# A change to a kernel

A Trainium2 kernel in Tile for eight cores. Each change is traced through the code before it is run; then its result is given, and at the end why.

## The inputs

From the reference program:

~~~python
kernel_name = 'mk_conv_preact_d2_conv_nchw512_1294a0'
~~~

The reference program's inputs, by name, type and shape, before any split over the cores:

~~~text
x: bfloat16 [2, 512, 64, 64]
L0_conv_ln_w: bfloat16 [512]
L0_conv_ln_b: bfloat16 [512]
L0_conv_in_proj_w: bfloat16 [2048, 512]
L0_conv_conv_w: bfloat16 [1024, 4]
L0_conv_conv_b: bfloat16 [1024]
L0_conv_x_proj_w: bfloat16 [64, 1024]
L0_conv_dt_proj_w: bfloat16 [1024, 32]
L0_conv_dt_proj_b: bfloat16 [1024]
L0_conv_A_log: bfloat16 [1024, 16]
L0_conv_D_skip: bfloat16 [1024]
L0_conv_out_proj_w: bfloat16 [512, 1024]
L1_conv_m: bfloat16 [1024, 512]
~~~

## The kernel

This version passes the check below. Parts that the changes do not touch are left out, as marked.

~~~python
from concourse import bass, mybir
from concourse.mybir import AluOpType as ALU, ActivationFunctionType as AF
from concourse.kernels.custom_comms.operand import get_peer_info
from concourse.libnrt import PhysicalAddress, logical_to_physical_core_id
from concourse.kernels.custom_comms.mesh import tile_mesh_allgather_device, tile_mesh_alltoall_device
BF = mybir.dt.bfloat16
F32 = mybir.dt.float32
RG = [list(range(8))]
PSUM = bass.MemoryType.PSUM
NS = 16
LENS = [512, 1024, 1024, 1024, 512]
T0 = [sum(LENS[:i]) for i in range(len(LENS))]
NCH = len(LENS)
GROUPS = [(0, 64, 1), (64, 128, 3), (448, 64, 1)]
def core_at(logical):
    return PhysicalAddress.from_phys(logical_to_physical_core_id(logical, node_id_4=0, trn_type="TRN2"), node_id=0)
def input_shard_spec():
    q4 = ("core_b", "hbm")
    return {
        "L0_conv_conv_w": (q4, None),
        "L0_conv_conv_b": (q4,),
        "L0_conv_x_proj_w": (None, q4),
        "L0_conv_dt_proj_w": (q4, None),
        "L0_conv_dt_proj_b": (q4,),
        "L0_conv_A_log": (q4, None),
        "L0_conv_D_skip": (q4,),
    }
class K:
    def __init__(self, tc, ins, outs):
        self.tc, self.nc, self.ins, self.out = tc, tc.nc, ins, outs[0]
    def inv_sqrt(self, out, in_, bias):
        nc = self.nc
        nc.scalar.activation(out, in_, AF.Ln, bias=bias)
        nc.scalar.activation(out, out, AF.Exp, scale=-0.5)
    def consts(self, cp):
        nc = self.nc
        on = self.ones = cp.tile([128, 128], BF, name="ones")
        nc.vector.memset(on[:], 1.0)
        ident = self.ident = cp.tile([128, 128], BF, name="ident")
        nc.gpsimd.affine_select(ident[:], on[:], pattern=[[-1, 128]], compare_op=ALU.is_equal, fill=0.0, base=0, channel_multiplier=1)
        g0 = cp.tile([128, 128], F32, name="g0")
        grp = self.grp = cp.tile([128, 128], F32, name="grp")
# ... lines 43 to 47 left out
        self.epsc = cp.tile([128, 1], F32, name="epsc")
        nc.vector.memset(self.epsc[:], 1e-5)
        self.sel = cp.tile([128, 32], BF, name="sel")
        sf = cp.tile([128, 4, 32], BF, name="self")
# ... lines 52 to 57 left out
    def build(self):
        tc, nc, ins = self.tc, self.nc, self.ins
        pid_s = nc.sync.partition_id()
        bat_s = pid_s // 4
        q_s = pid_s % 4
        xv = ins["x"].rearrange("b (k p) h w -> (b k) p (h w)", p=128)
        cp = self.cp = self.enter(tc.tile_pool(name="const", bufs=1))
        self.keep = self.enter(tc.tile_pool(name="keep", bufs=1))
        self.dk = self.enter(tc.tile_pool(name="dk", bufs=1, space=bass.MemoryType.DRAM))
        with tc.tile_pool(name="main", bufs=1) as mp, tc.tile_pool(name="wk", bufs=2) as wk, \
             tc.tile_pool(name="scan", bufs=3) as sp, tc.tile_pool(name="dram", bufs=2, space=bass.MemoryType.DRAM) as dp, \
             tc.tile_pool(name="psb", bufs=2, space=PSUM) as psb, tc.tile_pool(name="psy", bufs=1, space=PSUM) as psy, \
             tc.tile_pool(name="psm", bufs=2, space=PSUM) as psm:
# ... lines 71 to 74 left out
            self.hcar = mp.tile([128, 2, NS], BF, name="hcar")
            self.xhalo = mp.tile([128, 2, 4], BF, name="xhalo")
            self.WoT = mp.tile([128, 8, 512], BF, name="WoT")
            self.x1 = self.keep.tile([128, 4, 2, 512], BF, name="x1")
            self.st2 = self.keep.tile([128, 4, 2, NCH, 6], F32, name="st2")
            self.mblk = self.keep.tile([128, 512], BF, name="mblk")
# ... lines 81 to 84 left out
    def vec(self, name, key, k):
        raw = self.cp.tile([128, k], BF, name=name + "_raw")
        with self.nc.allow_non_contiguous_dma("small vector"):
            self.nc.scalar.dma_start(out=raw[:], in_=self.ins[key][:].rearrange("(k p) -> p k", p=128))
        return raw
    def f32(self, raw, name):
        t = self.cp.tile(list(raw[:].shape), F32, name=name)
        self.nc.vector.tensor_copy(t[:], raw[:])
        return t
    def head(self):
        tc, nc, ins, cp, mp, wk, psm = self.tc, self.nc, self.ins, self.cp, self.mp, self.wk, self.psm
        bat_s, q_s, pid_s = self.bat_s, self.q_s, self.pid_s
        bat_v = nc.vector.partition_id() // 4
        nc.scalar.preload_act_table_set("natural_log_exp_and_others")
        xst = self.keep.tile([128, 4096], BF, name="xst", tag="X", bufs=2)
# ... lines 100 to 102 left out
        W = wk.tile([128, 4, 512], BF, name="W", tag="xr", bufs=2)
# ... lines 104 to 111 left out
        cw = cp.tile([128, 2, 4], BF, name="cw")
        nc.scalar.dma_start(out=cw[:], in_=ins["L0_conv_conv_w"].rearrange("(k p) w -> p k w", p=128))
        al = cp.tile([128, 2, NS], BF, name="al")
        nc.scalar.dma_start(out=al[:], in_=ins["L0_conv_A_log"].rearrange("(k p) n -> p k n", p=128))
        dtw = cp.tile([128, 2, 32], BF, name="dtw")
        nc.scalar.dma_start(out=dtw[:], in_=ins["L0_conv_dt_proj_w"].rearrange("(k p) r -> p k r", p=128))
        xpw = cp.tile([64, 256], BF, name="xpw")
        nc.scalar.dma_start(out=xpw[:], in_=ins["L0_conv_x_proj_w"][:])
        self.consts(cp)
        ident = self.ident
        nc.vector.memset(self.xhalo[:], 0.0)
        st = mp.tile([128, 8, 6], F32, name="st")
        for i in range(8):
            nc.vector.bn_stats(st[:, i], xst[:, i * 512:(i + 1) * 512])
        mv = mp.tile([128, 2], F32, name="mv")
        nc.vector.bn_aggr(mv[:], st[:])
        ms = mp.tile([128, 2], F32, name="ms")
        nc.vector.scalar_tensor_tensor(ms[:, 1:2], mv[:, 0:1], mv[:, 0:1], mv[:, 1:2], op0=ALU.mult, op1=ALU.add)
        nc.vector.tensor_copy(ms[:, 0:1], mv[:, 0:1])
        ms8 = mp.tile([128, 8, 2], F32, name="ms8")
        tile_mesh_allgather_device(tc, ms8[:], ms[:], "R p f -> S p R f", replica_groups=RG)
        lnw, lnb = self.f32(lnw_b, "lnw"), None
        convb = self.convb = self.f32(convb_b, "convb")
# ... lines 135 to 137 left out
        aneg = self.aneg = cp.tile([128, 2, NS], F32, name="aneg")
        nc.scalar.activation(aneg[:], al[:], AF.Exp)
        nc.vector.tensor_scalar(aneg[:], aneg[:], -1.0, None, op0=ALU.mult)
        X = self.X
        x2s = []
        for g in range(2):
            x2 = wk.tile([128, 2, 512], BF, name="x2", tag="x2", bufs=2)
            x2s.append(x2)
        WT = wk.tile([128, 4, 512], BF, name="WT", tag="xr", bufs=2)
        for k in range(4):
            tp3 = psm.tile([128, 512], BF, name="tp3", tag="mm")
# ... lines 149 to 153 left out
        diagw = self.diagw = cp.tile([128, 2, 4, 128], BF, name="diagw")
        diagD = self.diagD = cp.tile([128, 2, 128], BF, name="diagD")
        xpT = self.xpT = cp.tile([128, 2, 64], BF, name="xpT")
        tp = psm.tile([128, 2, 64], BF, name="tp", tag="mm")
# ... lines 158 to 160 left out
        dtw4 = cp.tile([128, 2, 4, 32], BF, name="dtw4")
        for k_ in range(4):
            nc.vector.tensor_copy(dtw4[:, :, k_], dtw[:])
        dtwT = self.dtwT = cp.tile([128, 256], BF, name="dtwT")
        tp2 = psm.tile([128, 256], BF, name="tp2", tag="mm")
# ... lines 166 to 168 left out
        dtw64 = self.dtw64 = cp.tile([64, 256], BF, name="dtw64")
        nc.vector.memset(dtw64[:], 0.0)
        nc.vector.tensor_copy(dtw64[0:32], dtwT[0:32])
        cst = self.cst = cp.tile([128, 4], F32, name="cst")
        cps = psm.tile([128, 4], F32, name="cps", tag="mm")
# ... lines 174 to 177 left out
        gps = psm.tile([128, 16], F32, name="gps", tag="mm")
        nc.tensor.matmul(gps[:], lhsT=self.grp[:], rhs=ms8[:].rearrange("p r f -> p (r f)"), start=True, stop=True)
        self.warm(10)
        gm = mp.tile([128, 4, 2], F32, name="gm")
        nc.vector.tensor_copy(gm[:].rearrange("p k f -> p (k f)"), gps[:, bass.ds(bat_v * 8, 8)])
        m_c = gm[:, :, 0]
        var = mp.tile([128, 4], F32, name="var")
        nc.vector.tensor_mul(var[:], m_c, m_c)
        nc.vector.tensor_sub(var[:], gm[:, :, 1], var[:])
        a_c = mp.tile([128, 4], F32, name="a_c")
        self.inv_sqrt(a_c[:], var[:], self.epsc[:])
        b_c = mp.tile([128, 4], F32, name="b_c")
        nc.vector.scalar_tensor_tensor(b_c[:], m_c, -1.0, a_c[:], op0=ALU.mult, op1=ALU.mult)
        LL = wk.tile([128, 3, 4, 128], BF, name="LL", tag="yr", bufs=1)
        L1, L2, L3 = LL[:, 0], LL[:, 1], LL[:, 2]
        sc = mp.tile([128, 4, 3], F32, name="sc")
# ... lines 194 to 199 left out
        bs = mp.tile([128, 2], F32, name="bs")
        b2 = mp.tile([128, 4], F32, name="b2")
# ... lines 202 to 204 left out
        onesf = mp.tile([128, 128], F32, name="onesf")
        nc.gpsimd.memset(onesf[:], 1.0 / 512)
        bps = psm.tile([128, 2], F32, name="bps", tag="mm")
# ... lines 208 to 210 left out
        B12 = self.B12 = mp.tile([128, 2], F32, name="B12")
        nc.vector.tensor_copy(B12[:, 0:1], bps[:, 0:1])
        nc.vector.tensor_scalar(B12[:, 1:2], bps[:, 1:2], 1e-5, None, op0=ALU.add)
        row = self.row = mp.tile([2, 2], F32, name="row")
# ... lines 215 to 222 left out
        T = LENS[0]
        xin = wk.tile([128, 2, T + 4], BF, name="xin", tag="xin", bufs=1)
        rb = wk.tile([128, T], BF, name="rb", tag="rb", bufs=2)
        R2 = wk.tile([2, T], BF, name="R2", tag="R2", bufs=1)
        nc.vector.tensor_copy(xin[:, :, 0:4], self.xhalo[:])
        Xs = self.keep.tile([128, 4, 1024], BF, name="Xs", tag="X", bufs=2)
        nc.sync.dma_start(out=Xs[:], in_=self.xv[bass.ds(bat_s * 4, 4), :, bass.ds(q_s * 1024, 1024)].rearrange("k p t -> p k t"))
        Wo = wk.tile([128, 4, 1024], BF, name="Wo", tag="Q8", bufs=1)
        nc.sync.dma_start(out=Wo[:], in_=ins["L0_conv_out_proj_w"].rearrange("(k p) j -> p k j", p=128))
        s1 = psm.tile([128, 512], F32, name="s1", tag="mm")
        s2 = psm.tile([128, 512], F32, name="s2", tag="mm")
# ... lines 234 to 239 left out
        mu = wk.tile([128, 512], F32, name="mu", tag="xr", bufs=2)
        nc.scalar.activation(mu[:], s1[:], AF.Square, bias=B12[:, 0:1])
        mr = wk.tile([2, 512], F32, name="mr", tag="du", bufs=2)
# ... lines 243 to 246 left out
        alw = mp.tile([128, 4], F32, name="alw")
        nc.vector.tensor_mul(alw[:], a_c[:], lnw[:])
        WP = self.WP = mp.tile([128, 4, 512], BF, name="WP")
        GL = mp.tile([128, 4, 2], BF, name="GL")
# ... lines 251 to 254 left out
        S1 = self.psb.tile([128, 1024], F32, name="S1", tag="b")
        S2 = self.psb.tile([128, 1024], F32, name="S2", tag="b")
        for h in range(2):
# ... lines 258 to 260 left out
            for k in range(4):
                nc.tensor.matmul(S2[:, hs], lhsT=L3[:, k], rhs=Xs[:, k, hs], start=(k == 0), stop=False)
        gp = psm.tile([2, 512], F32, name="gp", tag="mm")
        for k in range(4):
            nc.tensor.matmul(gp[:], lhsT=GL[:, k], rhs=WT[:, k], start=(k == 0), stop=(k == 3))
        G = self.G = mp.tile([2, 512], BF, name="G")
        nc.scalar.copy(G[:], gp[:])
        xr = wk.tile([128, 4, 512], BF, name="xr0", tag="xr", bufs=2)
        for g in range(2):
            nc.vector.tensor_tensor(xr[:, 2 * g:2 * g + 2], X[:, 2 * g:2 * g + 2], rb[:].unsqueeze(1).to_broadcast([128, 2, 512]), op=ALU.mult)
            if g == 0:
                nc.vector.tensor_tensor(R2[:], rb[0:2], mr[:], op=ALU.mult)
        def proj(j):
            pj = psm.tile([128, 512], F32, name="pj", tag="mm")
            for k in range(4):
                nc.tensor.matmul(pj[:], lhsT=WP[:, k, j * 128:(j + 1) * 128], rhs=xr[:, k], start=(k == 0), stop=False)
            nc.tensor.matmul(pj[:], lhsT=G[:, j * 128:(j + 1) * 128], rhs=R2[:], start=False, stop=True)
            return pj
        sz = wk.tile([128, 2, T], BF, name="sz", tag="sz", bufs=2)
        xs = wk.tile([128, 2, T], BF, name="xs", tag="xs", bufs=2)
        de = wk.tile([128, 2, T], BF, name="de", tag="de", bufs=2)
        duT = wk.tile([128, 4, 256], BF, name="duT", tag="duT", bufs=2)
        BT = wk.tile([128, 4, NS], BF, name="BT", tag="BT", bufs=2)
        cd = self.dp.tile([NS, T], BF, name="cd", tag="cd")
        self.chunks[0] = dict(de=de, duT=duT, BT=BT, cd=cd, xs=xs, sz=sz, dg={})
        pj = [proj(j) for j in range(2)]
# ... lines 287 to 291 left out
        for j in range(2):
            pc = psm.tile([128, 512], F32, name="pc", tag="mm")
# ... lines 294 to 296 left out
        pq = psm.tile([64, 512], F32, name="pq", tag="mm")
        for j in range(2):
            nc.tensor.matmul(pq[:], lhsT=xpT[:, j], rhs=xs[:, j], start=(j == 0), stop=(j == 1))
        Q = wk.tile([64, 512], BF, name="Q", tag="Q", bufs=2)
        nc.vector.tensor_copy(Q[:], pq[:])
        Q8 = self.keep.tile([64, 8, 512], BF, name="Q8a", tag="X", bufs=2)
        tile_mesh_allgather_device(tc, Q8[:], Q[:], "R p f -> S p R f", replica_groups=RG)
        for j in range(2):
            pz = proj(2 + j)
            nc.scalar.activation(sz[:, j], pz[:], AF.Silu, bias=cst[:, 2 + j:3 + j])
        nc.scalar.preload_act_table(AF.Softplus)
        for h in range(2):
            hs = slice(h * 512, h * 512 + 512)
            for g in range(2):
                x2 = wk.tile([128, 2, 512], BF, name="x2", tag="x2", bufs=2)
                nc.vector.tensor_tensor(x2[:], Xs[:, 2 * g:2 * g + 2, hs], Xs[:, 2 * g:2 * g + 2, hs], op=ALU.mult)
                for k in range(2):
                    nc.tensor.matmul(S2[:, hs], lhsT=L2[:, 2 * g + k], rhs=x2[:, k], start=False, stop=(g == 1 and k == 1))
        slot = lambda i: Q8[:, bass.ds(self.b4_p + i, 1), :].rearrange("p o t -> p (o t)")
        cpp = psm.tile([NS, 512], F32, name="cpp", tag="mm")
        for i in range(4):
            nc.tensor.matmul(cpp[:], lhsT=ident[0:64, 48:64], rhs=slot(i), start=(i == 0), stop=(i == 3))
        cs = wk.tile([NS, 512], BF, name="cs", tag="cs", bufs=2)
        nc.vector.tensor_copy(cs[:], cpp[:])
        nc.sync.dma_start(out=cd[:], in_=cs[:])
        pvs = []
        for j in range(2):
            pv = psm.tile([128, 512], F32, name="pv", tag="mm")
# ... lines 325 to 328 left out
        tbp = psm.tile([128, 4, NS], F32, name="tbps", tag="mm")
# ... lines 330 to 333 left out
        du = wk.tile([128, 2, 512], BF, name="du", tag="du", bufs=2)
        tpd = psm.tile([128, 4, 256], BF, name="tpd", tag="mm")
# ... lines 336 to 344 left out
        self.slice_in = (S1, S2, Wo)
        self.load_x(1, bat_s)
    def slice_fin(self):
        tc, nc, wk, psm = self.tc, self.nc, self.wk, self.psm
        S1, S2, Wo = self.slice_in
        mu = wk.tile([128, 1024], F32, name="mus", tag="xr", bufs=2)
        nc.scalar.activation(mu[:], S1[:], AF.Square, bias=self.B12[:, 0:1])
        mr = wk.tile([2, 1024], F32, name="mrs", tag="xr", bufs=2)
        nc.scalar.activation(mr[:], S1[0:2], AF.Identity, bias=self.row[:, 1:2], scale=self.row[:, 0:1])
        nc.vector.tensor_sub(mu[:], S2[:], mu[:])
        nc.scalar.activation(mu[:], mu[:], AF.Ln, bias=self.B12[:, 1:2])
        rb = wk.tile([128, 1024], BF, name="rbs", tag="rb", bufs=2)
        nc.scalar.activation(rb[:], mu[:], AF.Exp, scale=-0.5)
        Rs = wk.tile([2, 1024], BF, name="Rs", tag="du", bufs=2)
        nc.vector.tensor_tensor(Rs[:], rb[0:2], mr[:], op=ALU.mult)
        rd = self.dk.tile([2, 1024], BF, name="rd")
        self.rall = self.dk.tile([8, 2, 1024], BF, name="rall")
        nc.sync.dma_start(out=rd[:], in_=Rs[:])
        tile_mesh_allgather_device(tc, self.rall[:].rearrange("r a t -> (r a t)"), rd[:].rearrange("a t -> (a t)"), "R e -> S (R e)", replica_groups=RG)
    def warm(self, k):
        w = self.psy.tile([128, 512], F32, name="wm", tag="y")
        for i in range(k):
            self.nc.tensor.matmul(w[:], lhsT=self.ident[:], rhs=self.X[:, i % 4], start=True, stop=True)
    def enter(self, cm):
        self.stack.append(cm)
        return cm.__enter__()
    def load_x(self, c, bat_s):
        X = self.keep.tile([128, 4, LENS[c]], BF, name="X", tag="X", bufs=2)
        t0 = T0[c]
        self.nc.sync.dma_start(out=X[:], in_=self.xv[bass.ds(bat_s * 4, 4), :, t0:t0 + LENS[c]].rearrange("k p t -> p k t"))
        self.X = X
    def late_m(self):
        nc, ins, wk, psm = self.nc, self.ins, self.wk, self.psm
        mk = ins["L1_conv_m"].rearrange("(k p) c -> p k c", p=128)
        M = self.keep.tile([128, 8, 512], BF, name="M", tag="X", bufs=2)
        nc.sync.dma_start(out=M[:], in_=mk)
        nc.sync.dma_start(out=self.mblk[:], in_=ins["L1_conv_m"][bass.ds(self.pid_s * 128, 128), :])
        nrm = self.mp.tile([128, 8], F32, name="nrm")
        mnT = self.mnT = self.keep.tile([128, 4, 1024], BF, name="mnT", tag="X", bufs=2)
        yield
        yield
        for kt in range(8):
            junk = wk.tile([128, 512], BF, name="junk", tag="x2", bufs=2)
            nc.scalar.activation(junk[:], M[:, kt], AF.Square, accum_out=nrm[:, kt:kt + 1])
            if kt % 2:
                yield
        nc.vector.tensor_scalar(nrm[:], nrm[:], 1e-24, None, op0=ALU.max)
        self.inv_sqrt(nrm[:], nrm[:], 0.0)
        yield
        for kt in range(8):
            dg = wk.tile([128, 128], BF, name="dgm", bufs=2)
            nc.gpsimd.tensor_scalar(dg[:], self.ident[:], nrm[:, kt:kt + 1], None, op0=ALU.mult)
            yield
            tp = psm.tile([128, 4, 128], F32, name="tpm", tag="mm")
            for ct in range(4):
                nc.tensor.matmul(tp[:, ct], lhsT=M[:, kt, ct * 128:(ct + 1) * 128], rhs=dg[:], start=True, stop=True)
            nc.scalar.copy(mnT[:, :, kt * 128:(kt + 1) * 128], tp[:])
            yield
    def front(self, c):
        tc, nc, wk, psm = self.tc, self.nc, self.wk, self.psm
        bat_s = self.bat_s
        T = LENS[c]
        H = T // 512
        nb = T // 128
        hsl = lambda h: slice(h * 512, h * 512 + 512)
        xin = wk.tile([128, 2, T + 4], BF, name="xin", tag="xin", bufs=1)
        rb = wk.tile([128, T], BF, name="rb", tag="rb", bufs=2)
        R2 = wk.tile([2, T], BF, name="R2", tag="R2", bufs=1)
        X = self.X
# ... lines 414 to 422 left out
        sz = wk.tile([128, 2, T], BF, name="sz", tag="sz", bufs=2)
        xs = wk.tile([128, 2, T], BF, name="xs", tag="xs", bufs=2)
        dt4 = wk.tile([128, T], BF, name="dt4", tag="dt4", bufs=1)
        bc4 = wk.tile([128, T], BF, name="bc4", tag="bc4", bufs=1)
        de = wk.tile([128, 2, T], BF, name="de", tag="de", bufs=2)
        duT = wk.tile([128, nb, 256], BF, name="duT", tag="duT", bufs=2)
        BT = wk.tile([128, nb, NS], BF, name="BT", tag="BT", bufs=2)
        cd = self.dp.tile([NS, T], BF, name="cd", tag="cd")
# ... lines 431 to 433 left out
        def proj(j, h):
            pj = psm.tile([128, 512], F32, name="pj", tag="mm")
            for k in range(4):
                nc.tensor.matmul(pj[:], lhsT=self.WP[:, k, j * 128:(j + 1) * 128], rhs=xrs[h][:, k], start=(k == 0), stop=False)
            nc.tensor.matmul(pj[:], lhsT=self.G[:, j * 128:(j + 1) * 128], rhs=R2[:, hsl(h)], start=False, stop=True)
            return pj
        def conv(j, h):
            pc = psm.tile([128, 512], F32, name="pc", tag="mm")
            for k in range(4):
                o = 1 + k + h * 512
                nc.tensor.matmul(pc[:], lhsT=self.diagw[:, j, k], rhs=xin[:, j, o:o + 512], start=(k == 0), stop=(k == 3))
            return pc
        def evac_x(j, h, pj):
            if c == 1:
                nc.vector.tensor_scalar(xin[:, j, 4 + h * 512:516 + h * 512], pj[:], self.cst[:, j:j + 1], None, op0=ALU.add)
            else:
                nc.scalar.activation(xin[:, j, 4 + h * 512:516 + h * 512], pj[:], AF.Identity, bias=self.cst[:, j:j + 1])
        copy = nc.vector.tensor_copy if c == 1 else nc.scalar.copy
        for h in range(H):
            xr = wk.tile([128, 4, 512], BF, name="xr", tag="xr", bufs=2)
# ... lines 454 to 457 left out
        if c + 1 < NCH:
            self.load_x(c + 1, bat_s)
        for h in range(H):
            p0 = proj(0, h)
            yield False
            evac_x(0, h, p0)
            p1 = proj(1, h)
            yield False
            evac_x(1, h, p1)
            c0 = conv(0, h)
            yield False
            c1 = conv(1, h)
            yield False
            nc.scalar.activation(xs[:, 0, hsl(h)], c0[:], AF.Silu, bias=self.convb[:, 0:1])
            nc.scalar.activation(xs[:, 1, hsl(h)], c1[:], AF.Silu, bias=self.convb[:, 1:2])
            yield True
            pq = psm.tile([64, 512], F32, name="pq", tag="mm")
            for j in range(2):
                nc.tensor.matmul(pq[:], lhsT=self.xpT[:, j], rhs=xs[:, j, hsl(h)], start=(j == 0), stop=(j == 1))
            z0 = proj(2, h)
            yield False
            Q = wk.tile([64, 512], BF, name="Q", tag="Q", bufs=2)
            copy(Q[:], pq[:])
            z1 = proj(3, h)
            yield False
            nc.scalar.activation(sz[:, 0, hsl(h)], z0[:], AF.Silu, bias=self.cst[:, 2:3])
            nc.scalar.activation(sz[:, 1, hsl(h)], z1[:], AF.Silu, bias=self.cst[:, 3:4])
            Q8 = wk.tile([64, 8, 512], BF, name="Q8", tag="Q8", bufs=1)
            tile_mesh_allgather_device(tc, Q8[:], Q[:], "R p f -> S p R f", replica_groups=RG)
            for s in range(4):
                nc.sync.dma_start(out=dt4[32 * s:32 * s + 32, hsl(h)], in_=Q8[0:32, bass.ds(bat_s * 4 + s, 1), :].rearrange("p o t -> p (o t)"))
                nc.sync.dma_start(out=bc4[32 * s:32 * s + 32, hsl(h)], in_=Q8[32:64, bass.ds(bat_s * 4 + s, 1), :].rearrange("p o t -> p (o t)"))
            yield True
        nc.vector.tensor_copy(self.xhalo[:], xin[:, :, T:T + 4])
        yield True
        dus = []
        for h in range(H):
            pvs = []
            for j in range(2):
                pv = psm.tile([128, 512], F32, name="pv", tag="mm")
# ... lines 498 to 504 left out
        tbp = psm.tile([128, nb, NS], F32, name="tbps", tag="mm")
# ... lines 506 to 508 left out
        def cmat(h):
            cp_ = psm.tile([NS, 512], F32, name="cpp", tag="mm")
            nc.tensor.matmul(cp_[:], lhsT=self.sel[:, NS:2 * NS], rhs=bc4[:, hsl(h)], start=True, stop=True)
            return cp_
        def cout(h, cp_):
            cs = wk.tile([NS, 512], BF, name="cs", tag="cs", bufs=2)
            copy(cs[:], cp_[:])
            nc.sync.dma_start(out=cd[:, hsl(h)], in_=cs[:])
        def dut(h):
            tp = psm.tile([128, 4, 256], BF, name="tpd", tag="mm")
            for i in range(4):
                for j in range(2):
                    nc.tensor.transpose(tp[:, i, j * 128:(j + 1) * 128], dus[h][:, j, i * 128:(i + 1) * 128], self.ident[:])
            return tp
        yield False
        c0 = cmat(0)
        for h in range(H):
            du = wk.tile([128, 2, 512], BF, name="du", tag="du", bufs=2)
# ... lines 527 to 544 left out
    def diag(self, c, n):
        nc = self.nc
        f = self.chunks[c]
        nb = LENS[c] // 128
        dg = self.wk.tile([128, nb, 128], BF, name="dg", tag="dg", bufs=17)
        nc.gpsimd.affine_select(dg[:], f["BT"][:, :, n].unsqueeze(2).to_broadcast([128, nb, 128]), pattern=[[0, nb], [-1, 128]], compare_op=ALU.is_equal, fill=0.0, base=0, channel_multiplier=1)
        f["dg"][n] = dg
    def post(self, c):
        tc, nc, wk = self.tc, self.nc, self.wk
        w = LENS[c] // 8
        o = T0[c] // 8
        ys = self.ysc[c]
        yr = wk.tile([128, 8, 2, w], BF, name="yr", tag="yr", bufs=1)
        xres = wk.tile([128, 4, 2, w], BF, name="xres", tag="xres", bufs=1)
        for k in range(4):
            nc.sync.dma_start(out=xres[:, k], in_=self.xo[:, k, :, bass.ds(self.pid_s * w + T0[c], w)])
        yield
        yield
        tile_mesh_alltoall_device(tc, yr[:], ys[:], "R p S a b -> S p R a b", replica_groups=RG)
        yield
        yield
        lag = []
        for be in range(2):
            for g in range(2):
                po = self.psm.tile([128, 2, w], F32, name="po", tag="mm")
                for i in range(2):
                    ct = 2 * g + i
                    for kt in range(8):
                        nc.tensor.matmul(po[:, i], lhsT=self.WoT[:, kt, ct * 128:(ct + 1) * 128], rhs=yr[:, 4 * be + kt // 2, kt % 2], start=(kt == 0), stop=False)
                    nc.tensor.matmul(po[:, i], lhsT=self.ident[:], rhs=xres[:, ct, be], start=False, stop=True)
                nc.scalar.copy(self.x1[:, 2 * g:2 * g + 2, be, o:o + w], po[:])
                lag += [(ct, be) for ct in (2 * g, 2 * g + 1)]
                while len(lag) > (4 if c + 1 < NCH else 2):
                    self.x1_stats(c, *lag.pop(0))
                yield
        if c + 1 < NCH:
            yield
        for ct, be in lag:
            self.x1_stats(c, ct, be)
    def x1_stats(self, c, ct, be):
        o, w = T0[c] // 8, LENS[c] // 8
        self.nc.vector.bn_stats(self.st2[:, ct, be, c], self.x1[:, ct, be, o:o + w])
    def out_t(self):
        nc, psm = self.nc, self.psm
        Wo = self.slice_in[2]
        for k in range(4):
            tp = psm.tile([128, 8, 128], BF, name="tpo", tag="mm")
            for kt in range(8):
                nc.tensor.transpose(tp[:, kt], Wo[:, k, kt * 128:(kt + 1) * 128], self.ident[:])
            nc.scalar.copy(self.WoT[:, :, k * 128:(k + 1) * 128], tp[:])
            yield
    def loop(self):
        nc, wk, sp = self.nc, self.wk, self.sp
        steps = [(c, j, n) for c in range(NCH) for j in range(2) for n in range(NS)]
        N = len(steps)
        first = [c * 2 * NS for c in range(NCH)]
        tE, tb, th, thc, tC, ty, self.ysc, self.bt_ready = {}, {}, {}, {}, {}, {}, {}, set()
        builds = [(c, n) for c in range(NCH) for n in range(NS)][3:]
        gens = []
        def load_c(s):
            c, j, n = steps[s]
            Cb = wk.tile([128, LENS[c]], BF, name="Cb", tag="Cb", bufs=5)
            nc.sync.dma_start(out=Cb[:], in_=self.chunks[c]["cd"][n:n + 1].to_broadcast([128, LENS[c]]))
            tC[s] = Cb
        def emit_e(s):
            c, j, n = steps[s]
            E = sp.tile([128, LENS[c]], BF, name="E", tag="E", bufs=5)
            nc.scalar.activation(E[:], self.chunks[c]["de"][:, j], AF.Exp, scale=self.aneg[:, j, n:n + 1])
            tE[s] = E
        def emit_b(s):
            c, j, n = steps[s]
            f = self.chunks[c]
            b = self.psb.tile([128, LENS[c]], F32, name="b", tag="b")
            for t in range(LENS[c] // 128):
                nc.tensor.matmul(b[:, t * 128:(t + 1) * 128], lhsT=f["duT"][:, t, j * 128:(j + 1) * 128], rhs=f["dg"][n][:, t], start=True, stop=True)
            tb[s] = b
        def emit_s(s):
            c, j, n = steps[s]
            T = LENS[c]
            hh = sp.tile([128, T], BF, name="hh", tag="hh", bufs=4)
            init = 0.0 if c == 0 else self.hcar[:, j, n:n + 1]
            nc.vector.tensor_tensor_scan(hh[:], tE.pop(s)[:], tb.pop(s)[:], initial=init, op0=ALU.mult, op1=ALU.add)
            if c + 1 < NCH:
                nc.gpsimd.tensor_copy(self.hcar[:, j, n:n + 1], hh[:, T - 1:T])
            th[s] = hh
        def emit_c(s, eng):
            hc = sp.tile([128, LENS[steps[s][0]]], BF, name="hc", tag="hc", bufs=4)
            eng.tensor_tensor(hc[:], th.pop(s)[:], tC.pop(s)[:], op=ALU.mult)
            thc[s] = hc
        def emit_y(s):
            c, j, n = steps[s]
            f = self.chunks[c]
            H = LENS[c] // 512
            if n == 0:
                ty[c, j] = self.psy.tile([128, LENS[c]], F32, name="y", tag="y")
                for h in range(H):
                    hs = slice(h * 512, h * 512 + 512)
                    nc.tensor.matmul(ty[c, j][:, hs], lhsT=self.diagD[:, j], rhs=f["xs"][:, j, hs], start=True, stop=False)
# ... lines 643 to 646 left out
        def gate(c, j):
            T = LENS[c]
            if j == 0:
                self.ysc[c] = wk.tile([128, 8, 2, T // 8], BF, name="ys", tag="ys", bufs=1)
            nc.vector.tensor_tensor(self.ysc[c][:, :, j, :], ty.pop((c, j))[:].rearrange("p (r i) -> p r i", r=8), self.chunks[c]["sz"][:, j].rearrange("p (r i) -> p r i", r=8), op=ALU.mult)
            if j == 1:
                gens.insert(0, self.post(c))
        def advance(lst):
            for g in list(lst):
                try:
                    next(g)
                except StopIteration:
                    lst.remove(g)
# ... lines 660 to 665 left out
        for s in range(3):
            emit_e(s)
        self.slice_fin()
        emit_b(0)
        for s in range(N + 5):
            if s < N:
                c, j, n = steps[s]
                if s == 0:
                    gens.append(self.out_t())
                if c == 3 and n == 0 and j == 0:
                    gens.append(self.late_m())
# ... lines 677 to 686 left out
            if s + 3 < N:
                emit_e(s + 3)
            built = False
            if builds:
                bc, bn = builds[0]
# ... lines 692 to 715 left out
    def tail(self, pid_s):
        tc, nc = self.tc, self.nc
        with tc.tile_pool(name="tl", bufs=1) as tp, tc.tile_pool(name="tw", bufs=3) as tw, \
             tc.tile_pool(name="pt", bufs=2, space=PSUM) as pt, tc.tile_pool(name="pq", bufs=4, space=PSUM) as pq:
# ... lines 720 to 735 left out
    def vq(self, tp, tw, pt, pq):
        tc, nc = self.tc, self.nc
        x1, mnT, ident = self.x1, self.mnT, self.ident
        mv = tp.tile([128, 4, 2, 2], F32, name="mv2")
# ... lines 740 to 742 left out
        sq = tp.tile([128, 4, 2], F32, name="sq2")
        nc.vector.tensor_mul(sq[:], mv[:, :, :, 0], mv[:, :, :, 0])
        nc.vector.tensor_add(mv[:, :, :, 1], mv[:, :, :, 1], sq[:])
        mv8 = tp.tile([128, 8, 16], F32, name="mv8")
        tile_mesh_allgather_device(tc, mv8[:], mv[:].rearrange("p a b c -> p (a b c)"), "R p f -> S p R f", replica_groups=RG)
        io = tp.tile([128, 1024], mybir.dt.int16, name="io")
        nc.gpsimd.iota(io[:], pattern=[[1, 1024]], base=0, channel_multiplier=0)
        w = pt.tile([128, 512], F32, name="wm2", tag="s")
        for i in range(8):
            nc.tensor.matmul(w[:], lhsT=ident[:], rhs=mnT[:, 0, 0:512], start=True, stop=True)
        mvs = tp.tile([128, 16], F32, name="mvs")
        nc.vector.tensor_reduce(mvs[:], mv8[:].rearrange("p r f -> p f r"), axis=mybir.AxisListType.X, op=ALU.add)
        gps = pq.tile([128, 16], F32, name="gps2", tag="q")
        nc.tensor.matmul(gps[:], lhsT=self.grp[:], rhs=mvs[:], start=True, stop=True)
        gs = tp.tile([128, 8, 2], F32, name="gs2")
        nc.vector.tensor_scalar(gs[:].rearrange("p a b -> p (a b)"), gps[:], 0.125, None, op0=ALU.mult)
        var = tp.tile([128, 8], F32, name="var2")
        nc.vector.tensor_mul(var[:], gs[:, :, 0], gs[:, :, 0])
        nc.vector.tensor_sub(var[:], gs[:, :, 1], var[:])
        a2 = tp.tile([128, 8], F32, name="a2")
        self.inv_sqrt(a2[:], var[:], self.epsc[:])
        b2 = tp.tile([128, 8], F32, name="b2_")
        nc.vector.scalar_tensor_tensor(b2[:], gs[:, :, 0], -1.0, a2[:], op0=ALU.mult, op1=ALU.mult)
        mb = tp.tile([128, 512], F32, name="mb")
        nc.gpsimd.tensor_scalar(mb[:], self.mblk[:], 0.999, None, op0=ALU.mult)
        xgq = tp.tile([128, 2, 4, 1024], BF, name="xgq", tag="r0")
        xg, xq = xgq[:, 0], xgq[:, 1]
        for be in range(2):
# ... lines 771 to 775 left out
        xT = tp.tile([128, 8, 512], BF, name="xT")
        ex = tp.tile([128, 8, 1024], BF, name="ex", tag="r1")
        oh = tp.tile([128, 8, 1024], BF, name="oh", tag="r2")
        eT = tp.tile([128, 8, 1024], BF, name="eT")
        sm = tp.tile([128, 8], F32, name="sm")
        mx = tp.tile([128, 8, 8], F32, name="mx")
        ix = tp.tile([128, 8, 8], mybir.dt.uint32, name="ix")
        ixf = tp.tile([128, 8], F32, name="ixf")
        nb = tp.tile([128, 8], F32, name="nb")
        rn = tp.tile([128, 8], F32, name="rn")
        ss = {}
        def score(tb):
            ss[tb] = pt.tile([128, 1024], F32, name="s", tag="s")
            for h in range(2):
                for ct in range(4):
                    nc.tensor.matmul(ss[tb][:, h * 512:(h + 1) * 512], lhsT=xg[:, ct, tb * 128:(tb + 1) * 128], rhs=mnT[:, ct, h * 512:(h + 1) * 512], start=(ct == 0), stop=(ct == 3))
        def flip(tb):
            tq = pq.tile([128, 512], BF, name="tq", tag="q")
            for ct in range(4):
                nc.tensor.transpose(tq[:, ct * 128:(ct + 1) * 128], xg[:, ct, tb * 128:(tb + 1) * 128], ident[:])
            return tq
        ep = {}
        def seg(f, g, tb):
            if tb == 0:
                ep[f, g] = pq.tile([128, 2, 256], F32, name="ep", tag="q") if g < 2 else pt.tile([128, 2, 256], F32, name="ep2", tag="s")
            for i in range(2):
                kt = 2 * g + i
                nc.tensor.matmul(ep[f, g][:, i], lhsT=oh[:, tb, kt * 128:(kt + 1) * 128], rhs=xT[:, tb, f * 256:f * 256 + 256], start=(tb == 0 and i == 0), stop=(tb == 7 and i == 1))
        def weigh(tb):
            nc.vector.reciprocal(rs[:, tb:tb + 1], sm[:, tb:tb + 1])
            dg = tw.tile([128, 128], BF, name="dgs")
            nc.gpsimd.tensor_scalar(dg[:], ident[:], rs[:, tb:tb + 1], None, op0=ALU.mult)
            return dg
        def weigh_t(tb, dg, g):
            tq = pq.tile([128, 4, 128], F32, name="tq2", tag="q")
            for i in range(4):
                kt = g * 4 + i
                nc.tensor.matmul(tq[:, i], lhsT=ex[:, tb, kt * 128:(kt + 1) * 128], rhs=dg[:], start=True, stop=True)
            return tq
        def weigh_c(tb, g, tq):
            nc.scalar.copy(eT[:, g * 4:g * 4 + 4, tb * 128:(tb + 1) * 128], tq[:])
        rs = tp.tile([128, 8], F32, name="rs")
        nps = pq.tile([128, 8], F32, name="nps", tag="q")
        def norms(be):
            sl = slice(4 * be, 4 * be + 4)
            for tb in range(4 * be, 4 * be + 4):
                for ct in range(4):
                    nc.tensor.matmul(nps[:, tb:tb + 1], lhsT=xq[:, ct, tb * 128:(tb + 1) * 128], rhs=self.ones[:, 0:1], start=(ct == 0), stop=(ct == 3))
            nc.vector.tensor_scalar(rn[:, sl], nps[:, sl], 1e-24, None, op0=ALU.max)
            self.inv_sqrt(rn[:, sl], rn[:, sl], 0.0)
# ... lines 826 to 861 left out
        es = tp.tile([128, 2, 8, 258], BF, name="es")
        er = tp.tile([128, 2, 8, 258], BF, name="er")
        nm = tp.tile([128, 2, 256], BF, name="nm")
        NM = tp.tile([128, 2, 8, 256], BF, name="NM")
        rc = tp.tile([128, 1], F32, name="rc")
        def pack(f, g):
            if g % 2:
                nc.scalar.copy(es[:, f, 2 * g:2 * g + 2, 0:256], ep[f, g][:])
            else:
                nc.vector.tensor_copy(es[:, f, 2 * g:2 * g + 2, 0:256], ep[f, g][:])
        def update(f):
            e = pq.tile([128, 258], F32, name="epr", tag="q")
# ... lines 874 to 886 left out
        def exchange(f):
            tile_mesh_alltoall_device(tc, er[:, f], es[:, f], "R p S f -> S p R f", replica_groups=RG)
        for g in range(4):
# ... lines 890 to 892 left out
            if g == 1:
                cps = pq.tile([128, 8], F32, name="cnt", tag="q")
# ... lines 895 to 902 left out
        for g in range(4):
# ... lines 904 to 906 left out
            if g == 1:
                update(0)
                self.rv = [tp.tile([128, 2, 4096], BF, name="rv%d" % ct, tag="r%d" % ((0, 3, 1, 4)[ct])) for ct in range(4)]
# ... lines 910 to 914 left out
        for ct in range(4):
            fo = tp.tile([128, 2, 512], BF, name="fo%d" % ct)
            for be in range(2):
                op = pq.tile([128, 512], F32, name="op", tag="q")
# ... lines 919 to 928 left out
    def send(self, a, b):
        tc, cc, rv = self.tc, self.cc, self.rv
        runs = [(o + k * w, w) for o, w, n in GROUPS for k in range(n)]
        for arm in tc.SwitchCoreId([mybir.EngineType.Pool], n=128):
# ... lines 933 to 937 left out
            for ct in range(a, b):
                for be in range(2):
# ... lines 940 to 947 left out
                    cc.remote_dma_fused([bass.RemoteDMATransfer(dma_engine_mask=mask, pieces=pieces)])
def kernel(tc, ins, outs):
    k = K(tc, ins, outs)
    k.stack = []
    k.chunks = {}
    k.build()
    for cm in reversed(k.stack):
        cm.__exit__(None, None, None)
~~~

## The check

Each version is built for the chip and then run in the instruction-level simulator with its race detector on. The run must end, and the outputs must be finite and agree with the reference within bounds. A version can fail by a data race, a semaphore race, a deadlock, NaN or inf, wrong values, a read of memory that it has not written, or a refusal by the build. The simulator fills memory that was never written with NaN and refuses most reads of bytes that still belong to an earlier tile. Tile gives a tile its slot at its first write; tiles of one tag take their slots in the order in which the code first writes them, while other ready work may be reordered; a deadlock over slots is found when the kernel is built.

## Change 1, to the kernel above

~~~diff
--- before.py
+++ after.py
@@ -177,7 +177,7 @@
         nc.vector.tensor_copy(cst[:], cps[:])
         gps = psm.tile([128, 16], F32, name="gps", tag="mm")
         nc.tensor.matmul(gps[:], lhsT=self.grp[:], rhs=ms8[:].rearrange("p r f -> p (r f)"), start=True, stop=True)
-        self.warm(10)
+        self.warm(6)
         gm = mp.tile([128, 4, 2], F32, name="gm")
         nc.vector.tensor_copy(gm[:].rearrange("p k f -> p (k f)"), gps[:, bass.ds(bat_v * 8, 8)])
         m_c = gm[:, :, 0]
@@ -222,7 +222,7 @@
             nc.gpsimd.tensor_scalar(diagD[:, j], ident[:], dskip[:, j:j + 1], None, op0=ALU.mult)
         T = LENS[0]
         xin = wk.tile([128, 2, T + 4], BF, name="xin", tag="xin", bufs=1)
-        rb = wk.tile([128, T], BF, name="rb", tag="rb", bufs=2)
+        rb = wk.tile([128, T], BF, name="rb", tag="rb", bufs=1)
         R2 = wk.tile([2, T], BF, name="R2", tag="R2", bufs=1)
         nc.vector.tensor_copy(xin[:, :, 0:4], self.xhalo[:])
         Xs = self.keep.tile([128, 4, 1024], BF, name="Xs", tag="X", bufs=2)
@@ -254,12 +254,13 @@
             nc.vector.tensor_scalar(WP[:, k], WT[:, k], alw[:, k:k + 1], None, op0=ALU.mult)
         S1 = self.psb.tile([128, 1024], F32, name="S1", tag="b")
         S2 = self.psb.tile([128, 1024], F32, name="S2", tag="b")
-        for h in range(2):
+        def slice_sums(h):
             hs = slice(h * 512, h * 512 + 512)
             for k in range(4):
                 nc.tensor.matmul(S1[:, hs], lhsT=L1[:, k], rhs=Xs[:, k, hs], start=(k == 0), stop=(k == 3))
             for k in range(4):
                 nc.tensor.matmul(S2[:, hs], lhsT=L3[:, k], rhs=Xs[:, k, hs], start=(k == 0), stop=False)
+        slice_sums(0)
         gp = psm.tile([2, 512], F32, name="gp", tag="mm")
         for k in range(4):
             nc.tensor.matmul(gp[:], lhsT=GL[:, k], rhs=WT[:, k], start=(k == 0), stop=(k == 3))
@@ -269,7 +270,7 @@
         for g in range(2):
             nc.vector.tensor_tensor(xr[:, 2 * g:2 * g + 2], X[:, 2 * g:2 * g + 2], rb[:].unsqueeze(1).to_broadcast([128, 2, 512]), op=ALU.mult)
             if g == 0:
-                nc.vector.tensor_tensor(R2[:], rb[0:2], mr[:], op=ALU.mult)
+                nc.gpsimd.tensor_tensor(R2[:], rb[0:2], mr[:], op=ALU.mult)
         def proj(j):
             pj = psm.tile([128, 512], F32, name="pj", tag="mm")
             for k in range(4):
@@ -297,7 +298,7 @@
         pq = psm.tile([64, 512], F32, name="pq", tag="mm")
         for j in range(2):
             nc.tensor.matmul(pq[:], lhsT=xpT[:, j], rhs=xs[:, j], start=(j == 0), stop=(j == 1))
-        Q = wk.tile([64, 512], BF, name="Q", tag="Q", bufs=2)
+        Q = wk.tile([64, 512], BF, name="Q", tag="QQ", bufs=1)
         nc.vector.tensor_copy(Q[:], pq[:])
         Q8 = self.keep.tile([64, 8, 512], BF, name="Q8a", tag="X", bufs=2)
         tile_mesh_allgather_device(tc, Q8[:], Q[:], "R p f -> S p R f", replica_groups=RG)
@@ -305,6 +306,7 @@
             pz = proj(2 + j)
             nc.scalar.activation(sz[:, j], pz[:], AF.Silu, bias=cst[:, 2 + j:3 + j])
         nc.scalar.preload_act_table(AF.Softplus)
+        slice_sums(1)
         for h in range(2):
             hs = slice(h * 512, h * 512 + 512)
             for g in range(2):
@@ -312,13 +314,12 @@
                 nc.vector.tensor_tensor(x2[:], Xs[:, 2 * g:2 * g + 2, hs], Xs[:, 2 * g:2 * g + 2, hs], op=ALU.mult)
                 for k in range(2):
                     nc.tensor.matmul(S2[:, hs], lhsT=L2[:, 2 * g + k], rhs=x2[:, k], start=False, stop=(g == 1 and k == 1))
+        mus = wk.tile([128, 1024], F32, name="mus", tag="xr", bufs=2)
+        nc.scalar.activation(mus[:], S1[:], AF.Square, bias=B12[:, 0:1])
+        mrs = wk.tile([2, 1024], F32, name="mrs", tag="xr", bufs=2)
+        nc.scalar.activation(mrs[:], S1[0:2], AF.Identity, bias=row[:, 1:2], scale=row[:, 0:1])
+        nc.vector.tensor_sub(mus[:], S2[:], mus[:])
         slot = lambda i: Q8[:, bass.ds(self.b4_p + i, 1), :].rearrange("p o t -> p (o t)")
-        cpp = psm.tile([NS, 512], F32, name="cpp", tag="mm")
-        for i in range(4):
-            nc.tensor.matmul(cpp[:], lhsT=ident[0:64, 48:64], rhs=slot(i), start=(i == 0), stop=(i == 3))
-        cs = wk.tile([NS, 512], BF, name="cs", tag="cs", bufs=2)
-        nc.vector.tensor_copy(cs[:], cpp[:])
-        nc.sync.dma_start(out=cd[:], in_=cs[:])
         pvs = []
         for j in range(2):
             pv = psm.tile([128, 512], F32, name="pv", tag="mm")
@@ -331,6 +332,12 @@
             for i in range(4):
                 nc.tensor.matmul(tbp[:, t], lhsT=Q8[:, bass.ds(self.b4_p + i, 1), t * 128:(t + 1) * 128].rearrange("p o t -> p (o t)"), rhs=ident[0:64, 32:48], start=(i == 0), stop=(i == 3))
         nc.vector.tensor_copy(BT[:], tbp[:])
+        cpp = psm.tile([NS, 512], F32, name="cpp", tag="mm")
+        for i in range(4):
+            nc.tensor.matmul(cpp[:], lhsT=ident[0:64, 48:64], rhs=slot(i), start=(i == 0), stop=(i == 3))
+        cs = wk.tile([NS, 512], BF, name="cs", tag="cs", bufs=1)
+        nc.vector.tensor_copy(cs[:], cpp[:])
+        nc.sync.dma_start(out=cd[:], in_=cs[:])
         du = wk.tile([128, 2, 512], BF, name="du", tag="du", bufs=2)
         tpd = psm.tile([128, 4, 256], BF, name="tpd", tag="mm")
         for j in range(2):
@@ -342,18 +349,12 @@
         nc.scalar.copy(duT[:, 2:4], tpd[:, 2:4])
         for n in range(3):
             self.diag(0, n)
-        self.slice_in = (S1, S2, Wo)
-        self.load_x(1, bat_s)
+        self.slice_in = (mus, mrs, Wo)
     def slice_fin(self):
         tc, nc, wk, psm = self.tc, self.nc, self.wk, self.psm
-        S1, S2, Wo = self.slice_in
-        mu = wk.tile([128, 1024], F32, name="mus", tag="xr", bufs=2)
-        nc.scalar.activation(mu[:], S1[:], AF.Square, bias=self.B12[:, 0:1])
-        mr = wk.tile([2, 1024], F32, name="mrs", tag="xr", bufs=2)
-        nc.scalar.activation(mr[:], S1[0:2], AF.Identity, bias=self.row[:, 1:2], scale=self.row[:, 0:1])
-        nc.vector.tensor_sub(mu[:], S2[:], mu[:])
+        mu, mr, Wo = self.slice_in
         nc.scalar.activation(mu[:], mu[:], AF.Ln, bias=self.B12[:, 1:2])
-        rb = wk.tile([128, 1024], BF, name="rbs", tag="rb", bufs=2)
+        rb = wk.tile([128, 1024], BF, name="rbs", tag="rb", bufs=1)
         nc.scalar.activation(rb[:], mu[:], AF.Exp, scale=-0.5)
         Rs = wk.tile([2, 1024], BF, name="Rs", tag="du", bufs=2)
         nc.vector.tensor_tensor(Rs[:], rb[0:2], mr[:], op=ALU.mult)
@@ -408,7 +409,7 @@
         nb = T // 128
         hsl = lambda h: slice(h * 512, h * 512 + 512)
         xin = wk.tile([128, 2, T + 4], BF, name="xin", tag="xin", bufs=1)
-        rb = wk.tile([128, T], BF, name="rb", tag="rb", bufs=2)
+        rb = wk.tile([128, T], BF, name="rb", tag="rb", bufs=1)
         R2 = wk.tile([2, T], BF, name="R2", tag="R2", bufs=1)
         X = self.X
         for h in range(H):
@@ -443,12 +444,19 @@
                 o = 1 + k + h * 512
                 nc.tensor.matmul(pc[:], lhsT=self.diagw[:, j, k], rhs=xin[:, j, o:o + 512], start=(k == 0), stop=(k == 3))
             return pc
-        def evac_x(j, h, pj):
-            if c == 1:
-                nc.vector.tensor_scalar(xin[:, j, 4 + h * 512:516 + h * 512], pj[:], self.cst[:, j:j + 1], None, op0=ALU.add)
+        copy = nc.vector.tensor_copy if c == 1 else nc.scalar.copy
+        def biased(out, ps, bias, act):
+            if act:
+                nc.scalar.activation(out, ps[:], AF.Identity, bias=bias)
             else:
-                nc.scalar.activation(xin[:, j, 4 + h * 512:516 + h * 512], pj[:], AF.Identity, bias=self.cst[:, j:j + 1])
-        copy = nc.vector.tensor_copy if c == 1 else nc.scalar.copy
+                nc.vector.tensor_scalar(out, ps[:], bias, None, op0=ALU.add)
+        def part(kind, j, h):
+            ps = conv(j, h) if kind == "c" else proj(j + 2 * (kind == "z"), h)
+            if kind == "p":
+                return lambda: biased(xin[:, j, 4 + h * 512:516 + h * 512], ps, self.cst[:, j:j + 1], c > 1)
+            if kind == "z":
+                return lambda: biased(sz[:, j, hsl(h)], ps, self.cst[:, 2 + j:3 + j], True)
+            return lambda: biased(xs[:, j, hsl(h)], ps, self.convb[:, j:j + 1], c > 1)
         for h in range(H):
             xr = wk.tile([128, 4, 512], BF, name="xr", tag="xr", bufs=2)
             xrs.append(xr)
@@ -457,37 +465,44 @@
                 yield True
         if c + 1 < NCH:
             self.load_x(c + 1, bat_s)
+        todo = [("p", 0, 0), ("p", 1, 0)]
+        if H > 1:
+            todo += [("c", 0, 0), ("c", 1, 0), ("z", 0, 0), ("z", 1, 0), ("p", 0, 1), ("p", 1, 1)]
+        todo += [("z", 0, H - 1), ("z", 1, H - 1)]
+        evac = None
+        for kind, j, h in todo:
+            if evac:
+                evac()
+            evac = part(kind, j, h)
+            yield False
+        evac()
+        c0 = conv(0, H - 1)
+        yield False
+        c1 = conv(1, H - 1)
+        yield False
+        if H > 1:
+            nc.scalar.activation(xs[:, :, hsl(0)], xs[:, :, hsl(0)], AF.Silu)
+        nc.scalar.activation(xs[:, 0, hsl(H - 1)], c0[:], AF.Silu, bias=self.convb[:, 0:1])
+        nc.scalar.activation(xs[:, 1, hsl(H - 1)], c1[:], AF.Silu, bias=self.convb[:, 1:2])
+        nc.scalar.activation(sz[:], sz[:], AF.Silu)
+        yield True
+        Q = wk.tile([64, T], BF, name="Q", tag="QQ", bufs=1)
+        pqs = []
         for h in range(H):
-            p0 = proj(0, h)
-            yield False
-            evac_x(0, h, p0)
-            p1 = proj(1, h)
-            yield False
-            evac_x(1, h, p1)
-            c0 = conv(0, h)
-            yield False
-            c1 = conv(1, h)
-            yield False
-            nc.scalar.activation(xs[:, 0, hsl(h)], c0[:], AF.Silu, bias=self.convb[:, 0:1])
-            nc.scalar.activation(xs[:, 1, hsl(h)], c1[:], AF.Silu, bias=self.convb[:, 1:2])
-            yield True
             pq = psm.tile([64, 512], F32, name="pq", tag="mm")
             for j in range(2):
                 nc.tensor.matmul(pq[:], lhsT=self.xpT[:, j], rhs=xs[:, j, hsl(h)], start=(j == 0), stop=(j == 1))
-            z0 = proj(2, h)
-            yield False
-            Q = wk.tile([64, 512], BF, name="Q", tag="Q", bufs=2)
-            copy(Q[:], pq[:])
-            z1 = proj(3, h)
-            yield False
-            nc.scalar.activation(sz[:, 0, hsl(h)], z0[:], AF.Silu, bias=self.cst[:, 2:3])
-            nc.scalar.activation(sz[:, 1, hsl(h)], z1[:], AF.Silu, bias=self.cst[:, 3:4])
-            Q8 = wk.tile([64, 8, 512], BF, name="Q8", tag="Q8", bufs=1)
-            tile_mesh_allgather_device(tc, Q8[:], Q[:], "R p f -> S p R f", replica_groups=RG)
-            for s in range(4):
-                nc.sync.dma_start(out=dt4[32 * s:32 * s + 32, hsl(h)], in_=Q8[0:32, bass.ds(bat_s * 4 + s, 1), :].rearrange("p o t -> p (o t)"))
-                nc.sync.dma_start(out=bc4[32 * s:32 * s + 32, hsl(h)], in_=Q8[32:64, bass.ds(bat_s * 4 + s, 1), :].rearrange("p o t -> p (o t)"))
-            yield True
+            pqs.append(pq)
+        yield False
+        for h in range(H):
+            copy(Q[:, hsl(h)], pqs[h][:])
+        Q8 = wk.tile([64, 8, T], BF, name="Q8", tag="Q8", bufs=1)
+        tile_mesh_allgather_device(tc, Q8[:], Q[:], "R p f -> S p R f", replica_groups=RG)
+        for s in range(4):
+            nc.sync.dma_start(out=dt4[32 * s:32 * s + 32], in_=Q8[0:32, bass.ds(bat_s * 4 + s, 1), :].rearrange("p o t -> p (o t)"))
+            nc.sync.dma_start(out=bc4[32 * s:32 * s + 32], in_=Q8[32:64, bass.ds(bat_s * 4 + s, 1), :].rearrange("p o t -> p (o t)"))
+        yield True
+        yield True
         nc.vector.tensor_copy(self.xhalo[:], xin[:, :, T:T + 4])
         yield True
         dus = []
@@ -511,7 +526,7 @@
             nc.tensor.matmul(cp_[:], lhsT=self.sel[:, NS:2 * NS], rhs=bc4[:, hsl(h)], start=True, stop=True)
             return cp_
         def cout(h, cp_):
-            cs = wk.tile([NS, 512], BF, name="cs", tag="cs", bufs=2)
+            cs = wk.tile([NS, 512], BF, name="cs", tag="cs", bufs=1)
             copy(cs[:], cp_[:])
             nc.sync.dma_start(out=cd[:, hsl(h)], in_=cs[:])
         def dut(h):
@@ -650,7 +665,7 @@
                 self.ysc[c] = wk.tile([128, 8, 2, T // 8], BF, name="ys", tag="ys", bufs=1)
             nc.vector.tensor_tensor(self.ysc[c][:, :, j, :], ty.pop((c, j))[:].rearrange("p (r i) -> p r i", r=8), self.chunks[c]["sz"][:, j].rearrange("p (r i) -> p r i", r=8), op=ALU.mult)
             if j == 1:
-                gens.insert(0, self.post(c))
+                gens.insert(0 if c else len(gens), self.post(c))
         def advance(lst):
             for g in list(lst):
                 try:
@@ -663,14 +678,16 @@
         odd = 0
         for s in range(4):
             load_c(s)
-        for s in range(3):
+        self.load_x(1, self.bat_s)
+        emit_e(0)
+        self.slice_fin()
+        for s in range(1, 4):
             emit_e(s)
-        self.slice_fin()
         emit_b(0)
         for s in range(N + 5):
             if s < N:
                 c, j, n = steps[s]
-                if s == 0:
+                if s == first[1] - 3:
                     gens.append(self.out_t())
                 if c == 3 and n == 0 and j == 0:
                     gens.append(self.late_m())
@@ -684,8 +701,8 @@
                 if s == max(first[f] - 4, 0):
                     assert fr is None
                     fr = self.front(f + 1)
-            if s + 3 < N:
-                emit_e(s + 3)
+            if s + 4 < N:
+                emit_e(s + 4)
             built = False
             if builds:
                 bc, bn = builds[0]
~~~

### Trace

1. Hunks in order.
 - `warm(6)`: fewer dummy matmuls into `psy` tag "y".
 - Head `rb`: tag "rb" goes to bufs=1.
 - `slice_sums(h)`: S1/S2 matmuls of half 1 move after `proj(2+j)`.
 - `R2` product moves to gpsimd.
 - Head `Q`: tag "QQ", bufs=1.
 - `mus`/`mrs` (tag "xr") move from `slice_fin` into `head`.
 - The `cpp`/`cs`/`cd` block moves after `BT`; `cs` goes to bufs=1.
 - `slice_in` becomes (mus, mrs, Wo); `load_x(1)` leaves `head`.
 - `slice_fin` uses the two ready tiles; `rbs` bufs=1.
 - `front`: `todo`/`part`/`biased` replace the per-half sequence; one `Q [64, T]`, one `Q8 [64, 8, T]`.
 - `gate`: post(0) is appended instead of inserted first.
 - `loop`: `load_x(1)` before `slice_fin`, `emit_e` four ahead, `out_t` appended at `s == first[1] - 3`.

2. `warm(6)`: each dummy matmul has start and stop set and nothing printed reads `wm`. The count is free.

3. Are the split S1/S2 sums still correct? S1 is [128, 1024] F32, two 2 KiB banks; half 0 takes columns 0-511 and half 1 takes 512-1023, so one bank each. `slice_sums(1)` starts half 1 before the `L2` matmuls add to it with `start=False`. Half 0 of S2 stays open while other banks are used; the Trainium skill says that a first matmul clears bits only in its own bank. Closed by the `hs` slice.

4. Is `R2` legal on gpsimd? `rb` is a `wk` tile, `mr` is a `wk` tile and `R2` is too: all SBUF, so the rule that GpSimd cannot touch PSUM is met. `mr` is [2, 512] and `rb[0:2]` matches.

5. `mus`, `mrs`: `B12` and `row` are local names (`B12 = self.B12`, `row = self.row`). S1 and S2 are complete before them. Tag "xr" order in the head is W, WT, mu, xr0, mus, mrs over two slots. Does `mrs` hang on `xr0`? The last readers of xr0 are `proj(2)` and `proj(3)`, which precede in code and need neither mus nor mrs. The next "xr" user is front(1), after `slice_fin` has read both. No cycle.

6. Single-slot tags. "rb": head rb, rbs, front rb; each is read out by code earlier than its successor (`xr`/`R2` in the head, then `Rs`). "QQ": the head Q is read by its allgather before front's. "cs": the DMA to `cd` releases it. These only serialise.

7. `emit_e` four ahead: the prologue writes E(0) to E(3); step 0 writes E(4), so five tiles for bufs=5. At a middle trip s=20, E(24) needs E(19)'s slot, released by scan 19, which precedes. At the last trip the guard `s + 4 < N` stops it. E's slots suffice. At s=28, `emit_e(32)` reads `self.chunks[1]["de"]`, so front(1) must have emitted `de` by then.

8. The new front for c=1, T=1024, H=2: todo is p0 p1 of half 0, c0 c1, z0 z1, p0 p1 of half 1, z0 z1: ten parts. Half 0 conv comes after both half 0 evacuations, since `evac()` precedes the next `part`; the c at j=1 likewise. `xs` half 0 receives conv plus bias, then Silu without bias: same value. All of `sz` is biased, then Silu once. For H=1: p0, p1, z0, z1, then both convs. Values close.

9. Space. Q8's tag grows from 8 KiB (Wo: 4×1024×2 = 8192 bytes) to 8×1024×2 = 16384 bytes, while rb gives back 2048 and cs 1024; the Q tag stays at 2048. Net growth is 5120 bytes. The visible tags come to about 207 KiB: wk about 137232 bytes, scan 26624, keep 26560, with main and const near 21 KiB. The limit is about 208 KiB, and hidden tiles keep the total from being formed exactly. This stays a modest risk with no finding.

10. Tag "Q8" has bufs=1 and now what sequence? `Wo = wk.tile([128, 4, 1024], BF, name="Wo", tag="Q8", bufs=1)` is first written by DMA in the head. The next first write is front(1)'s `Q8`, by its allgather. Wo's slot is free only after all accessors of Wo. Its readers are in `out_t`: `nc.tensor.transpose(tp[:, kt], Wo[:, k, ...])`. Formerly `out_t` was appended at s=0, and its four groups could precede front(1)'s Q8. Now it is appended at `s == first[1] - 3` = 32 - 3 = 29.

11. Has front(1) written Q8 before step 29? front(1) is created at `s == max(first[0] - 4, 0)` = 0. At s = first[1] - 4 = 28 the line `assert fr is None` must hold before front(2) is made, so front(1) is finished by step 28. Step 7's read of `de` says the same. How the generator is advanced is left out, but this line fixes the end. So Q8 and everything after it in front(1) come in code before any transpose of Wo.

12. Could the scheduler pull the transposes forward and free Wo? They write `tp = psm.tile([128, 8, 128], BF, name="tpo", tag="mm")`, and tag "mm" (two slots) is first written in code order. Earlier in that order stand front(1)'s `cpp` tiles from `cmat`: `nc.tensor.matmul(cp_[:], lhsT=self.sel..., rhs=bc4[:, hsl(h)], ...)`. `bc4` is filled by sync DMAs out of `Q8[32:64, ...]`. So tpo waits for cpp's turn, cpp waits for bc4, bc4 for Q8, Q8 for Wo's slot, and Wo's slot for the transposes that write tpo. The ring closes, on every schedule.

13. Remaining: post(0) appended after `out_t` keeps WoT written before its readers; post(0) arises at the gate of chunk 0, near the end of that chunk. `load_x(1)` still precedes front(1), which reads `self.X`. Its tag "X" slot comes from Xs or Q8a, whose readers are all in the head. Neither adds a fault.

14. The certain fault is the slot cycle through tag "Q8" and tag "mm": moving `out_t` to step 29 leaves Wo holding the single Q8 slot that front(1) needs. It should be found when the kernel is built, as a deadlock. The space risk of step 9 ranks behind it, being only possible.

Verdict before the run: it deadlocks (chance of passing: 3 in 100).

### Result

The version deadlocked.

~~~text
concourse.bass_interp.DeadlockException: Deadlock detected!
Tile Q8_1002 (needed by I-1004, InstRemoteDMABroadcastHostgenTriggerAnt from custom_comms/mesh.py::135) is waiting for a slot of tag 'Q8' (without tag= or offset=, a tile's tag is its name) of pool 'wk' (bufs=1); all of that tag's slots are held by Wo_359.
If the tiles on a line above must be live at the same time, raise bufs= for their tag or give some of them another tag.
Core 0, ins I-1005, InstRegisterAlu from custom_comms/mesh.py::135 deadlocked waiting for instruction I-1004, InstRemoteDMABroadcastHostgenTriggerAnt from custom_comms/mesh.py::135 to start in instruction I-1005
Core 0, ins I-1007, InstRemoteDMABroadcastHostgenTriggerAnt from custom_comms/mesh.py::144 deadlocked waiting for instruction I-1004, InstRemoteDMABroadcastHostgenTriggerAnt from custom_comms/mesh.py::135 to complete in instruction I-1007
Core 0, ins I-1007, InstRemoteDMABroadcastHostgenTriggerAnt from custom_comms/mesh.py::144 deadlocked waiting for instruction I-1005, InstRegisterAlu from custom_comms/mesh.py::135 to start in instruction I-1007
Core 0, ins I-1008, InstRemoteWaitInc from custom_comms/mesh.py::156 deadlocked waiting for instruction I-1007, InstRemoteDMABroadcastHostgenTriggerAnt from custom_comms/mesh.py::144 to complete in instruction I-1008
Core 0, ins I-1008, InstRemoteWaitInc from custom_comms/mesh.py::156 deadlocked waiting for instruction I-1004, InstRemoteDMABroadcastHostgenTriggerAnt from custom_comms/mesh.py::135 to start in instruction I-1008
Core 0, ins I-1009, InstDMACopy from kernel.py::502 deadlocked waiting for instruction I-1008, InstRemoteWaitInc from custom_comms/mesh.py::156 to complete in instruction I-1009
Core 0, ins I-1010, InstDMACopy from kernel.py::503 deadlocked waiting for instruction I-1008, InstRemoteWaitInc from custom_comms/mesh.py::156 to complete in instruction I-1010
[cut]
~~~

## Trying a fix

Steps 10 to 12 found it: the message's `Q8_1002`, needed by I-1004, is front(1)'s `Q8`, and `Wo_359` holds the only slot of tag 'Q8'. The message is cut after I-1010. A repair must place Wo's transposes before the first "mm" tile that depends on Q8.

~~~diff
--- before.py
+++ after.py
@@ -688,5 +688,5 @@
             if s < N:
                 c, j, n = steps[s]
-                if s == first[1] - 3:
+                if s == 0:
                     gens.append(self.out_t())
                 if c == 3 and n == 0 and j == 0:
~~~

With `out_t` appended at step 0, its four `tpo` groups likely come before front(1)'s `pv` and `cpp`, as before the change, so Wo can be released without Q8. The new front yields about as often ahead of `pv`, but the advance code is left out. The 16384-byte Q8 slot keeps the space total near 207 KiB, and reordered evacuations could hide a value fault; both seem less likely than a pass. Chance of passing: 80 in 100.

The patched version passed the check.

The run confirms that appending `out_t` at `s == 0` cures the fault for the check; the patched version was not run on a chip. It gives up the move of Wo's transposes to step 29. "A repair must place Wo's transposes before" goes too far: loading Wo after front(1)'s Q8 would also break the ring. The forecast says that the advance code is left out, so its order of `tpo` and `pv` is partly a guess.

## Why change 1 failed

The deciding rule, that tiles of one tag are first written in code order, comes from the check's text. It binds twice here: Q8 follows Wo in their single slot, and `tpo` follows front(1)'s `cpp` in tag "mm". Before the change `out_t` joined at s = 0, so its transposes could precede the "mm" tiles that wait for Q8.

On a chip. The build stops while the instructions are being ordered, so no program exists and nothing reaches a chip.

The trace in hindsight. Steps 10 to 12 decided it, and they hold. The message confirms the Wo and Q8 end of the ring; the printed part of the message does not show the `cpp` link, which follows from the printed code and the rule on first writes. The pass with `out_t` back at s = 0 agrees with it. Only an aside in step 11 says too much: the read of `de` at s = 28 shows that front(1) has emitted `de`, and it is the assert that shows front(1) finished.

Step 8's "same value" is inexact: `xs` and `sz` are BF tiles, so where the biased sum is stored before Silu it is rounded to bf16 once more than before. The patched version keeps this, so it is within the bounds.

Steps 7 and 13 rest partly on left-out loop lines: for when generators are advanced and, in step 7, for where `emit_s` is called; step 11 gets round that with the printed assert. The doubt about space in step 9 is settled: the patched version keeps the 16384-byte Q8 and the single-slot tags, and passes.

To carry over. When a consumer is moved later in a kernel whose tags have few slots, check whether the tile it frees shares a tag with one first written before the new position. Check too whether another tag's first-write order keeps the scheduler from moving that consumer back ahead.
